# A change to a kernel

A Trainium2 kernel in raw Bass. Each change is traced through the code before it is run; then its result is given, and at the end why.

## The inputs

The reference program's inputs, by name, type and shape:

~~~text
L0_attn_x: float32 [4, 1024, 256]
L0_attn_conv_w: float32 [256, 1, 4]
L0_attn_conv_b: float32 [256]
L0_attn_Win: float32 [256, 80]
L0_attn_b_in: float32 [80]
L0_attn_Wout: float32 [16, 256]
L0_attn_b_out: float32 [256]
L0_attn_A_log: float32 [16]
L0_ffn_gate_w: float32 [8, 256]
L0_ffn_gate_b: float32 [8]
L0_ffn_w1: float32 [8, 256, 1024]
L0_ffn_b1: float32 [8, 1024]
L0_ffn_w2: float32 [8, 1024, 256]
L0_ffn_b2: float32 [8, 256]
L1_attn_a: float32 [64, 64]
L1_attn_b: float32 [64, 64]
L1_attn_c: float32 [64, 64]
L1_ffn_w_gate: float32 [704, 256]
L1_ffn_w_up: float32 [704, 256]
L1_ffn_w_down: float32 [256, 704]
~~~

## The kernel

This version passes the check below. Parts that the changes do not touch are left out, as marked.

~~~python
from contextlib import ExitStack
import concourse.bass as bass
from concourse import mybir
F32 = mybir.dt.float32
I32 = mybir.dt.int32
U32 = mybir.dt.uint32
ALU = mybir.AluOpType
ACT = mybir.ActivationFunctionType
AX_X = mybir.AxisListType.X
P = 128
B, L, D = 4, 1024, 256
TB = L // P
NT = B * TB
KT = D // P
LN_EPS = 1e-5
NS = 16
# ... lines 17 to 27 left out
NK, KD = 64, 64
CH = D // NK
UNITS = 2 * NT
HG = 4
LO_GROUPS = 8
LO_ACT = 4
PAIRS = NK // 2
QUAD = 8
BATCHES = PAIRS // QUAD
VROWS = P
VLAST = 511
SHIFTS = 3
CARRY = TB - 1
R_SIZE = 8320
FI = 704
FB = 16
FHALF = FI // 2
# ... lines 45 to 50 stand in the diff
LOWEST = -1e30
def build(nc, x, conv_w, conv_b, Win, b_in, Wout, b_out, A_log, gate_w, gate_b, w1, b1, w2, b2,
          ka, kb, kc, w_gate, w_up, w_down, out):
    ctx = ExitStack()
    with ctx:
        def sb(name, shape, dt=F32):
            return ctx.enter_context(nc.sbuf_tensor(name, shape, dt))
        def sem(name):
            return ctx.enter_context(nc.semaphore(name))
# ... lines 60 to 73 left out
        RAW = 2 * FT * D + KT * FI
        O_AT = W1_CUR + RAW + 2 * PAIRS * KD
        assert VROWS * (KD + 1) <= RAW + 2 * PAIRS * KD
        W1 = sb("W1", [P, O_AT + PAIRS * P])
        W2 = sb("W2", [P, E * HT * D])
        R = sb("R", [P, R_SIZE])
        X = sb("X", [P, NT, D])
        ident = sb("ident", [P, P])
        iota = sb("iota", [P, P])
        mv = sb("mv", [P, NT, 2])
        ve = sb("ve", [P, NT])
        rstd = sb("rstd", [P, NT])
# ... lines 86 to 108 left out
        Xf = X[:, :, :].rearrange("p i d -> p (i d)")
# ... lines 110 to 114 left out
        wq_w, wq_m = carve(Xf, at, FI), carve(Xf, at, FI)
        kprod = carve(Xf, [at[0] - 2 * FI], 8, KD)
        wq_max = carve(Xf, at, FI // FB)
        wq_scale, wq_inv = [kk[:, k * (FI // FB):(k + 1) * (FI // FB)] for k in range(2)]
# ... lines 119 to 158 left out
        before = carve(R, at, P)
# ... lines 160 to 207 left out
        hq = [carve(W1, at, FI) for _ in range(2)]
        hqT = carve(W1, at, FT, P)
        hq_w, hq_m = [[carve(W1, at, FI) for _ in range(2)] for _ in range(2)]
        qx_w, qx_m = [[carve(W1, at, D) for _ in range(2)] for _ in range(2)]
        hq_scale = [carve(W1, at, FI // FB) for _ in range(2)]
        qx_scale = [carve(W1, at, D // FB) for _ in range(2)]
        hq_inv, qx_inv = carve(W1, at, FI // FB), carve(W1, at, D // FB)
# ... lines 215 to 225 left out
        psum = [ctx.enter_context(nc.psum_tensor(f"bank{k}", [P, 2, 512], F32)) for k in range(4)]
        w1_cur = [W1[:, k * KT * H:(k + 1) * KT * H].rearrange("p (k n) -> p k n", k=KT) for k in range(2)]
        def bank(k):
            return psum[k // 2][:, k % 2, :]
        def step_rows(v, j):
            return v.rearrange("p (b j) -> p j b", j=TB)[:, j, :]
        S = {}
        def s(name):
            if name not in S:
                S[name] = sem(name)
            return S[name]
# ... lines 237 to 241 left out
        def _(sp):
            sp.dma_start(X[:, 0:4, :], x_tiles[:, 0:4, :]).then_inc(s("x_in0"), 16)
            for g in range(1, NT // 4):
                sp.dma_start(X[:, 4 * g:4 * g + 4, :], x_tiles[:, 4 * g:4 * g + 4, :]).then_inc(s(f"x_in{g}"), 16)
            sp.wait_ge(s("rows_clear"), 3)
            for b in range(B):
                own = slice(32 * b, 32 * b + NS)
# ... lines 249 to 256 left out
                sp.dma_start(woB[own, D * b:D * (b + 1)], Wout).then_inc(s("cols_in"), 16)
# ... lines 258 to 262 left out
            sp.dma_start(gbr, gate_b.rearrange("(a n) -> a n", a=1).broadcast_to([P, E])).then_inc(s("late_in"), 16)
# ... lines 264 to 281 left out
            sp.dma_start(B2, b2.rearrange("(a e) n -> a (e n)", a=1).broadcast_to([P, E * D])).then_inc(s("b2_in"), 16)
# ... lines 283 to 298 left out
            def load_direct(n):
                sp.wait_ge(s(f"t_stored{n}"), 16)
                sp.dma_start(T0[:, 2 * QUAD * n:2 * QUAD * (n + 1), :], t_rows[:, 2 * QUAD * n:2 * QUAD * (n + 1), :]).then_inc(s("operators_in"), 16)
# ... lines 302 to 311 left out
            def load_in(n):
                sp.dma_start(G[:, 2 * QUAD * n:2 * QUAD * (n + 1), :],
                             w_rows[2 * QUAD * n:2 * QUAD * (n + 1), :, :].rearrange("h t p -> t h p")).then_inc(s(f"g_in{n}"), 16)
# ... lines 315 to 317 left out
            for t in range(2, SLOT_TILES):
# ... lines 319 to 349 left out
                if t == 52:
# ... lines 351 to 354 left out
                    sp.dma_start(wgu[0][0:FLAST, FT - 1, :], w_gate[(FT - 1) * P:FI, :]).then_inc(s("wq_in"), 16)
                if t == 53:
                    sp.dma_start(wgu[1][:, 0:FT - 1, :], w_up[0:(FT - 1) * P, :].rearrange("(r p) n -> p r n", p=P)
                                 ).then_inc(s("wq_in"), 16)
                    sp.dma_start(wgu[1][0:FLAST, FT - 1, :], w_up[(FT - 1) * P:FI, :]).then_inc(s("wq_in"), 16)
# ... lines 360 to 365 left out
            sp.wait_ge(s("wq_ready"), 2 * FT + 2 * KT)
            sp.wait_ge(s("scattered0"), 16 * (SLOT_TILES // 2 + 1))
            sp.wait_ge(s("scattered1"), 16 * (SLOT_TILES // 2))
            for g in range(NT // 4):
                sp.dma_start(X[:, 4 * g:4 * g + 4, :], x2_tiles[:, 4 * g:4 * g + 4, :]).then_inc(s(f"x_in{g}"), 16)
            for n in range(1, BATCHES):
                load_in(n)
            with sp.Fori(0, NT) as i:
                sp.wait_ge(s("rows_done"), i + 1)
                sp.dma_start(out_tiles[:, bass.ds(i, 1), :], X[:, bass.ds(i, 1), :]).then_inc(s("stored"), 16)
            sp.wait_ge(s("stored"), 16 * NT)
        @block.gpsimd
        def _(pool):
            pool.sem_inc(s("y_free"), 2)
            nc.gpsimd.memset(ident[:, :], 0.0).then_inc(s("pool_step"), 1)
# ... lines 381 to 403 left out
            def roots(g, var, done, own):
                pool.wait_ge(s(var), g + 1)
                r, m = own(rstd), own(minus)
                nc.gpsimd.tensor_tensor(r, own(ve), neghalf[:, :], ALU.pow).then_inc(s(var + "_pow"), 1)
                pool.wait_ge(s(var + "_pow"), 2 * g + 1)
                nc.gpsimd.tensor_tensor(m, r, own(mv[:, :, 0]), ALU.mult).then_inc(s(var + "_pow"), 1)
# ... lines 410 to 426 left out
            def gather(t, k, own):
                nc.gpsimd.tensor_copy(gather_ids[k][:, :], table_id[:, bass.ds(t, 1)]).then_inc(s("gather_copied"), 1)
                pool.wait_ge(s("gather_copied"), own)
# ... lines 430 to 436 left out
            def scatter(t, k):
                pool.wait_ge(s("y_ready"), t + 1)
                pool.sem_inc(s("pool_passed"), 1)
                pool.indirect_dma_start(out=x2_rows, in_=y_out[k], in_offset=None, compute_op=ALU.add,
# ... lines 441 to 465 left out
            for g in range(NT // 4):
                roots(g, "ln2_var", "ln2_root", lambda v: v[:, 4 * g:4 * g + 4])
# ... lines 468 to 473 left out
            def root(i, k, var, used, ve_, mv_, rs_, nb_, done):
                pool.wait_ge(s(var), i + 1)
                if not isinstance(i, int) or i > 1:
# ... lines 477 to 480 left out
            def root3(i, k):
                root(i, k, "ln3_var", "ln3_applied", ve3, mv3, rs3, nb3, "ln3_root")
            def root4(i, k):
                root(i, k, "ln4_var", "rows_done", ve4, mv4, rs4, nb4, "ln4_root")
            def rounded(dst, w_, m_, scale, w):
                nb = w // FB
                blocks = lambda v: v.rearrange("p (b f) -> p b f", f=FB)
                link(nc.gpsimd.tensor_tensor(w_, w_, m_, ALU.subtract))
                return nc.gpsimd.tensor_tensor(blocks(dst), blocks(w_), scale.unsqueeze(2).broadcast_to([P, nb, FB]), ALU.mult)
            def round_x(i, k):
                pool.wait_ge(s("qx_summed"), i + 1)
                if not isinstance(i, int) or i > 1:
                    pool.wait_ge(s("qx_transposed"), i - 1)
                rounded(qx[k], qx_w[k], qx_m[k], qx_scale[k], D).then_inc(s("qx_ready"), 1)
            def round_h(i, k):
                pool.wait_ge(s("hq_summed"), i + 1)
                rounded(hq[k], hq_w[k], hq_m[k], hq_scale[k], FI).then_inc(s("hq_ready"), 1)
            def tile(i, k, ahead=4, behind=True):
                if ahead > 3:
# ... lines 500 to 515 stand in the diff
            with pool.Fori(4, NT - 5, 2) as i2:
                steps["base"] = (i2 - 4) * POOL_LINKS
                for k in range(2):
                    tile(i2 + k, k)
            assert steps["n"] - before_loop == 2 * POOL_LINKS
            steps["base"] = (NT - 4 - 4 - 2) * POOL_LINKS
            for i in range(NT - 4, NT):
                tile(i, i % 2, ahead=NT - 1 - i)
# ... lines 524 to 526 left out
        def _(act):
# ... lines 528 to 536 left out
            def x_cols_in(b):
                for jj in range(TB // 2):
                    act.wait_ge(s("x_transposed"), b * (TB // 2) + jj + 1)
                    nc.scalar.copy(xT[:, b, :, 1 + 256 * jj:257 + 256 * jj],
# ... lines 541 to 551 left out
            def rows_in(b, kind, row):
                nc.scalar.activation(row[32 * b:32 * b + 2 * NS, :],
                                     psum[1 + b % 2].rearrange("p a n -> p (a n)")[2 * NS * kind:2 * NS * (kind + 1), :],
# ... lines 555 to 567 left out
            for b in range(B):
# ... lines 569 to 574 left out
                if b == XC - 1:
                    act.wait_ge(s("gate_parts"), 1)
                    nc.scalar.copy(b1T[:, :], bank(0)[:, 0:E * HT])
                    nc.scalar.copy(woT.rearrange("p k n -> p (k n)"), bank(0)[:, E * HT:E * HT + 4 * NS]).then_inc(s("woT_ready"), 1)
            halves = [slice(h * (L // 2), (h + 1) * (L // 2)) for h in range(2)]
            for h, own in enumerate(halves):
                act.wait_ge(s("soft_arg"), h + 1)
                nc.scalar.activation(s_v[:, own], s_u[:, own], ACT.Exp).then_inc(s("act_step"), 1)
            for h, own in enumerate(halves):
                act.wait_ge(s("act_step"), h + 1)
                nc.scalar.activation(s_u[:, own], s_v[:, own], ACT.Ln, bias=1.0).then_inc(s("soft_log"), 1)
            for h, own in enumerate(halves):
                act.wait_ge(s("soft_plus"), h + 1)
                nc.scalar.activation(scanA[:, own], s_v[:, own], ACT.Exp, scale=a_neg).then_inc(s("Abar_ready"), 1)
            act.wait_ge(s("woG_done"), 1)
            for b in range(B):
                own = slice(32 * b, 32 * b + 2 * NS)
                last = nc.scalar.copy(woG[own, own], bank(0)[own, P:P + 2 * NS])
            last.then_inc(s("woG_ready"), 1)
            def logits_out(h):
                act.wait_ge(s("logits_y"), h + 1)
                nc.scalar.copy(lg[:, 512 * h:512 * h + 512], bank(6 + h)).then_inc(s("lg_ready"), 1)
            def ln_apply(g, root, done, tiles):
                act.wait_ge(s(root), g + 1)
                for j in tiles:
                    last = nc.scalar.activation(X[:, j, :], X[:, j, :], ACT.Identity, bias=minus[:, j:j + 1],
                                                scale=rstd[:, j:j + 1])
                last.then_inc(s(done), 1)
            for h in range(2):
                logits_out(h)
            for j in range(TB):
                ln_apply(j, "ln1_root", "x1_ready", range(j, NT, TB))
# ... lines 607 to 609 left out
            def place_hots(g):
                if g >= LO_GROUPS:
                    act.wait_ge(s("hot_used"), HG * (g - LO_GROUPS + 1))
                own = lo_group[g % LO_GROUPS]
                for u in range(HG):
                    i, c = u // 2, u % 2
                    nc.scalar.activation(own[:, i, c, :], iota[:, :], ACT.Square,
                                         bias=r_nlo[:, c, 2 * g + i:2 * g + i + 1]).then_inc(s("act_square"), 1)
                act.wait_ge(s("act_square"), HG * (g // LO_ACT + 1))
                for i in range(2):
                    tok = slice(2 * g + i, 2 * g + i + 1)
                    last = nc.scalar.activation(own[:, i, :, :], own[:, i, :, :], ACT.Relu, bias=r_tok[:, tok], scale=r_ntok[:, tok])
# ... lines 622 to 642 left out
            def x_cols(t, k):
                act.wait_ge(s("xg_used"), t + 1)
                if not isinstance(t, int) or t > 1:
                    act.wait_ge(s("h_done"), 2 * t - 2)
                nc.scalar.copy(xgT[k].rearrange("p k n -> p (k n)"), bank(0)[:, 0:D]).then_inc(s("xgT_ready"), 1)
# ... lines 648 to 668 left out
            for m in range(2):
                for k in range(KT):
                    act.wait_ge(s("wq_transposed"), n + 1)
                    n += 1
                    nc.scalar.copy(wguT[m][:, k, :], psum[1 + (n - 1) % 3].rearrange("p a n -> p (a n)")[:, 0:FI]
                                   ).then_inc(s("wqT_ready"), 1)
            for k in range(KT):
                act.wait_ge(s("wq_transposed"), n + 1)
                n += 1
                src = psum[1 + (n - 1) % 3].rearrange("p a (b n) -> p (a b) n", n=P)
# ... lines 679 to 685 stand in the diff
                        act.wait_ge(s("state_entered"), n + 1)
                    else:
                        act.wait_ge(s("state_done"), SHIFTS * n + m)
                    nc.scalar.copy(carried[m][n % 2].rearrange("p a q b j c -> p a (q b j c)"),
                                   psum[n % 2][:, :, 0:QUAD // 2 * B * CARRY * CH]).then_inc(s("state_read"), 1)
            def x_evac(i, k):
                act.wait_ge(s("qx_transposed"), i + 1)
                nc.scalar.copy(qxT[k].rearrange("p k n -> p (k n)"), bank(7)[:, D:2 * D]).then_inc(s("qxT_ready"), 1)
            def gate_silu(i):
                act.wait_ge(s("gate_done"), i + 1)
                if not isinstance(i, int) or i:
                    act.wait_ge(s("h_mul"), i)
                nc.scalar.activation(silu.rearrange("p (a n) -> p a n", a=2), psum[0][:, :, 0:FHALF],
                                     ACT.Silu).then_inc(s("silu_ready"), 1)
            def h_evac(i):
                act.wait_ge(s("hq_transposed"), 2 * i + 1)
                act.wait_ge(s("down_done"), i + 1)
                nc.scalar.copy(hqT[:, 0:4, :].rearrange("p k n -> p (k n)"), bank(6)).then_inc(s("hqT_ready"), 1)
# ... lines 704 to 709 stand in the diff
                act.wait_ge(s("ln3_root"), i + 1)
                nc.scalar.activation(rows(i), rows(i), ACT.Identity, bias=nb3[k], scale=rs3[k]).then_inc(s("ln3_applied"), 1)
            def out_apply(i, k):
                act.wait_ge(s("ln4_root"), i + 1)
                nc.scalar.activation(rows(i), rows(i), ACT.Identity, bias=nb4[k], scale=rs4[k]
                                     ).then_inc(s("rows_done"), 1)
            def tile(i, k, ahead=4, behind=2):
                if behind > 0:
                    h_evac(i - 1)
                if ahead > 0:
                    gate_silu(i + 1)
                if ahead > 1:
                    x_evac(i + 2, k)
                if ahead > 3:
                    in_apply(i + 4, k)
                if behind > 1:
                    out_apply(i - 2, k)
            for i in range(4):
                in_apply(i, i % 2)
                if i == 1:
                    x_evac(0, 0)
            gate_silu(0)
            x_evac(1, 1)
            for i in range(4):
                tile(i, i % 2, behind=i)
# ... lines 735 to 743 stand in the diff
                pe.sem_inc(s(name), 1)
            pe.wait_ge(s("ident_ready"), 1)
            def x_turned(b, lo=0, hi=TB // 2):
                for jj in range(lo, hi):
                    if jj % 2 == 0:
                        pe.wait_ge(s(f"x_in{(b * TB + 2 * jj) // 4}"), 16)
# ... lines 750 to 752 left out
                    for k in range(KT):
                        for j in range(2):
                            last = nc.tensor.transpose(bank(jj % 2)[:, 256 * k + P * j:256 * k + P * j + P],
                                                       X[:, b * TB + 2 * jj + j, k * P:(k + 1) * P], ident[:, :])
                    last.then_inc(s("x_transposed"), 1)
            def gate_turned():
# ... lines 759 to 762 left out
                for k in range(KT):
                    last = nc.tensor.transpose(bank(6)[:, k * E:(k + 1) * E], gwr[0:E, k * P:(k + 1) * P], ident[0:E, 0:E])
# ... lines 765 to 774 left out
            def parts_turned():
# ... lines 776 to 778 left out
                nc.tensor.transpose(bank(0)[:, 0:E * HT], b1r[0:E * HT, :], ident[0:E * HT, 0:E * HT])
                for k in range(KT):
                    at_ = E * HT + 2 * NS * k
                    last = nc.tensor.transpose(bank(0)[:, at_:at_ + 2 * NS], woB[0:2 * NS, k * P:(k + 1) * P], ident[0:2 * NS, 0:2 * NS])
# ... lines 783 to 790 left out
            def project(b):
# ... lines 792 to 796 left out
                for h in range(2):
                    for k in range(KT):
                        last = nc.tensor.matmul(psum[1 + b % 2][0:WIDE, h, :], w96[:, k, :], xc[:, b % XC, k, 512 * h:512 * h + 512],
# ... lines 800 to 863 left out
            nc.tensor.transpose(bank(3)[:, 0:TAB], r_places, ident[0:TAB, 0:TAB]).then_inc(s("places_turned"), 1)
# ... lines 865 to 896 left out
            def tile(t, q, landed, loads):
                k = q % 2
                e = expert(t)
                up(t + 1, 1 - k, loads)
                pe.wait_ge(s(f"gathered{(q + 2) % XRING}"), landed)
                pe.wait_ge(s("xgT_ready"), t + 2)
                for kt in range(KT):
                    last = nc.tensor.transpose(bank(0)[:, P * kt:P * kt + P],
                                               xg[(q + 2) % XRING][:, P * kt:P * kt + P], ident[:, :])
                last.then_inc(s("xg_used"), 1)
                down(t, k, e)
# ... lines 908 to 916 left out
            for m in range(2):
                for k in range(KT):
                    if n >= 3:
                        pe.wait_ge(s("wqT_ready"), n - 2)
                    elif n == 0:
                        pe.wait_ge(s("wq_ready"), 2 * FT + 2 * KT)
                    for r in range(FT):
                        w = P if r < FT - 1 else FLAST
                        last = nc.tensor.transpose(psum[1 + n % 3].rearrange("p a n -> p (a n)")[:, P * r:P * r + w],
                                                   wgu[m][0:w, r, k * P:(k + 1) * P], ident[0:w, 0:w])
                    last.then_inc(s("wq_transposed"), 1)
                    n += 1
            for k in range(KT):
                pe.wait_ge(s("wqT_ready"), n - 2)
                for r in range(FT):
                    w = P if r < FT - 1 else FLAST
                    last = nc.tensor.transpose(psum[1 + n % 3].rearrange("p a n -> p (a n)")[0:w, P * r:P * r + P],
                                               wdn[:, k, P * r:P * r + w], ident[:, :])
                last.then_inc(s("wq_transposed"), 1)
                n += 1
            def channels(n, q, par):
                h = (n * QUAD + q) * 2 + par
                return h, X4[:, :, :, h * CH:(h + 1) * CH]
            def state(n, q):
                a, r = q // (QUAD // 2), q % (QUAD // 2)
                return psum[n % 2][:, a, r * B * CARRY * CH:(r + 1) * B * CARRY * CH].rearrange(
                    "p (b j c) -> p b j c", b=B, j=CARRY)
            def held(m, n, q):
                return carried[m][n % 2][:, q // (QUAD // 2), q % (QUAD // 2), :, :, :]
            def rows_out(par, q):
                return psum[2 + par][:, q // (QUAD // 2), :].rearrange(
                    "p (b j q c) -> p b j q c", b=B, j=TB, q=QUAD // 2)[:, :, :, q % (QUAD // 2), :]
            def enter(n):
                pe.wait_ge(s(f"g_in{n}"), 16)
                for q in range(QUAD):
                    for par in range(2):
                        h, xs = channels(n, q, par)
                        last = nc.tensor.matmul(state(n, q)[par * KD:(par + 1) * KD], G[:, h, :], xs[:, :, 0:CARRY, :],
                                                start=(q % (QUAD // 2) == 0), stop=False, skip_group_check=True)
                last.then_inc(s("state_entered"), 1)
            def carry(n, m):
                d = 1 << m
                pe.wait_ge(s("state_read"), (SHIFTS + 1) * n + m + 1)
                for q in range(QUAD):
                    for par in range(2):
                        ps = slice(par * KD, (par + 1) * KD)
                        last = nc.tensor.matmul(state(n, q)[ps, :, d:CARRY, :], Vm[m][ps, n * QUAD + q, :],
# ... lines 964 to 1009 stand in the diff
                    pe.wait_ge(s("qxT_ready"), i)
                if not isinstance(i, int) or i > 2:
                    pe.wait_ge(s("hqT_ready"), 2 * i - 4)
                for kt in range(KT):
                    last = nc.tensor.transpose(bank(7)[:, D + P * kt:D + P * kt + P], qx[k][:, P * kt:P * kt + P], ident[:, :])
                last.then_inc(s("qx_transposed"), 1)
            def gate_up(i, k):
                pe.wait_ge(s("qxT_ready"), i + 1)
                later = not isinstance(i, int) or i > 0
                if later:
                    pe.wait_ge(s("silu_ready"), i)
                for m, done in enumerate(("gate_done", "up_done")):
                    if m == 1 and later:
                        pe.wait_ge(s("h_mul"), i)
                    for half in range(2):
                        for kt in range(KT):
                            last = nc.tensor.matmul(psum[m][:, half, 0:FHALF], qxT[k][:, kt, :],
                                                    wguT[m][:, kt, FHALF * half:FHALF * half + FHALF],
# ... lines 1028 to 1037 stand in the diff
                    w = P if r < FT - 1 else FLAST
                    last = nc.tensor.transpose(psum[3].rearrange("p a n -> p (a n)")[0:w, P * r:P * r + P],
# ... lines 1040 to 1059 stand in the diff
                if ahead > 1:
                    qx_cols(i + 2, k)
# ... lines 1062 to 1067 stand in the diff
            for i in range(4):
                tile(i, i % 2, behind=i > 0)
            with pe.Fori(4, NT - 3, 2) as i2:
                for k in range(2):
                    tile(i2 + k, k)
            for i in range(NT - 2, NT + 1):
                tile(i, i % 2, ahead=NT - 1 - i)
        @block.vector
        def _(dve):
# ... lines 1077 to 1086 left out
            link(V.tensor_reduce(ksum[0:E, 4:5], gwr[0:E, :], AX_X, ALU.add))
            link(V.tensor_scalar(ksum[0:E, 4:5], ksum[0:E, 4:5], 1.0 / D, None, ALU.mult))
            V.tensor_scalar(gwr[0:E, :], gwr[0:E, :], ksum[0:E, 4:5], None, ALU.subtract).then_inc(s("gw_centred"), 1)
            link(V.tensor_reduce(ksum[:, 0:1], kar, AX_X, ALU.add, apply_absolute_value=True))
# ... lines 1091 to 1097 left out
            link(V.copy_predicated(a_1, kmask.bitcast(I32).broadcast_to([P, KD]), kanorm))
# ... lines 1099 to 1107 left out
            for k in range(KT):
                last = V.tensor_tensor(wide[:, k, 1:3, 0:NS], pair[:, k, :, :, 0], pair[:, k, :, :, 1], ALU.add)
            link(last)
            V.tensor_scalar(w96[:, :, 2 * NS:], w96[:, :, 2 * NS:], 0.5, None, ALU.mult).then_inc(s("w96_ready"), 1)
            def convolve(b):
                m = b % XC
                dve.wait_ge(s("first_tap"), KT * (b + 1))
                for tap in range(1, TAPS):
                    for k in range(KT):
                        last = V.scalar_tensor_tensor(out=xc[:, m, k, 0:L - 1], in0=xT[:, b, k, tap:tap + L - 1],
                                                      scalar=cw[:, k, tap:tap + 1], in1=xc[:, m, k, 0:L - 1],
                                                      op0=ALU.mult, op1=ALU.add)
# ... lines 1120 to 1128 left out
            link(V.tensor_reduce(at_bias, ident[:, :].rearrange("p (b n) -> p n b", n=2 * NS)[:, NS, :], AX_X, ALU.add))
            V.tensor_copy(b_rows[:, 0:1], b_cols[:, 0:1])
            V.tensor_tensor(b_rows[:, 1:2], b_cols[:, 1:2], b_cols[:, 2:3], ALU.add)
            link(V.tensor_tensor(b_rows[:, 2:3], b_cols[:, 3:4], b_cols[:, 4:5], ALU.add))
            link(V.tensor_scalar(b_rows[:, 1:3], b_rows[:, 1:3], 0.5, None, ALU.mult))
            V.tensor_tensor(b_rows[:, 2:3], b_rows[:, 2:3], at_bias, ALU.add).then_inc(s("rows_bias"), 1)
# ... lines 1135 to 1138 left out
            link(V.tensor_tensor(a_safe, a_neg, a_small, ALU.subtract))
# ... lines 1140 to 1142 left out
            def rows_late(b, kind, row):
                V.tensor_scalar(row[32 * b:32 * b + 2 * NS, :],
                                psum[1 + b % 2].rearrange("p a n -> p (a n)")[2 * NS * kind:2 * NS * (kind + 1), :],
                                b_rows[2 * NS * kind:2 * NS * (kind + 1), kind:kind + 1], None, ALU.add).then_inc(s("rowC_in"), 1)
# ... lines 1147 to 1161 left out
            for h, own in enumerate(halves):
# ... lines 1163 to 1174 left out
                V.tensor_tensor(scanC[:, own], scanC[:, own], rowC[:, own], ALU.mult).then_inc(s("scanC_ready"), 1)
            def ln_var(tiles, own, done):
# ... lines 1177 to 1182 left out
                V.tensor_scalar(own(ve), own(mv[:, :, 1]), LN_EPS, None, ALU.add).then_inc(s(done), 1)
            def ln1_in(j):
                dve.wait_ge(s("y1_done"), j + 1)
                ins = V.tensor_tensor(X4[:, :, j, :], X4[:, :, j, :],
# ... lines 1187 to 1207 left out
            V.tensor_tensor(te(r_p), te(r_p), bt(r_red[:, 0, :]), ALU.subtract).then_inc(s("centered"), 1)
# ... lines 1209 to 1222 left out
            V.tensor_tensor_scan(r_exc, r_reset.rearrange("p e t -> p (e t)"), r_p2, 0.0, ALU.mult, ALU.add).then_inc(s("picked"), 1)
# ... lines 1224 to 1245 left out
            def expert_of(e):
# ... lines 1247 to 1249 left out
                elif e < E - 1:
                    V.scalar_tensor_tensor(out=r_tx[:, e % 2, :], in0=iota[:, 0:TAB], scalar=r_e[:, 1, e:e + 1],
                                           in1=r_tx[:, 1 - e % 2, :], op0=ALU.is_ge, op1=ALU.add).then_inc(s("expert_step"), 1)
                else:
                    V.tensor_copy(tile_expert[:, :], r_tx[0:1, (E - 2) % 2, :]).then_inc(s("experts_ready"), 1)
            numbers = lambda n: iota[:, 0:n].unsqueeze(1).unsqueeze(1).broadcast_to([P, 2, 2, n])
            places = lambda v, g, n: v[:, :, 2 * g:2 * g + 2].rearrange("p c i -> p i c").unsqueeze(3).broadcast_to([P, 2, 2, n])
# ... lines 1257 to 1269 left out
            V.scalar_tensor_tensor(out=table_id[:, :], in0=tab, scalar=-1.0, in1=r_tf[:, 1, :], op0=ALU.add, op1=ALU.add
                                   ).then_inc(s("table_ready"), 1)
            def v_steps(lo, hi):
                for r in range(lo, min(hi, VLAST)):
# ... lines 1274 to 1282 left out
                    V.scalar_tensor_tensor(out=vw[:, then, 1:], in0=a_1, scalar=vw[:, now, KD:KD + 1],
                                           in1=vw[:, now, 0:KD], op0=ALU.mult, op1=ALU.add).then_inc(s("v_step"), 1)
            def taps(c):
                dve.wait_ge(s("v_step"), 8 * c + 8)
                link(V.tensor_tensor(kprod, vw[:, 8 * c:8 * c + 8, 1:], c_1.unsqueeze(1).broadcast_to([P, 8, KD]), ALU.mult))
                V.tensor_reduce(kk[:, 8 * c:8 * c + 8], kprod, AX_X, ALU.add).then_inc(s("kk_done"), 1)
            def y_bias(t, k, e):
                dve.wait_ge(s("y_done"), t + 3)
                dve.wait_ge(s("y_free"), t + 1)
                V.tensor_tensor(y_out[k], bank(6)[:, 0:D], B2[:, bass.ds(e * D, D)], ALU.add).then_inc(s("y_biased"), 1)
# ... lines 1293 to 1296 left out
            def quantize(dst, src, n, w):
                nb = w // FB
                blocks = lambda v: v.rearrange("p (b f) -> p b f", f=FB)
                each = lambda v: v[0:n, 0:nb].unsqueeze(2).broadcast_to([n, nb, FB])
                ww, mm = wq_w[0:n, 0:w], wq_m[0:n, 0:w]
                q_max, q_scale, q_inv = wq_max, wq_scale, wq_inv
                link(V.tensor_reduce(q_max[0:n, 0:nb], blocks(src), AX_X, ALU.max, apply_absolute_value=True))
                link(V.tensor_scalar(q_scale[0:n, 0:nb], q_max[0:n, 0:nb], 1.0 / 6.0, 1e-12, ALU.mult, ALU.max))
                link(V.reciprocal(q_inv[0:n, 0:nb], q_scale[0:n, 0:nb]))
                link(V.scalar_tensor_tensor(out=blocks(ww), in0=blocks(src), scalar=BELOW, in1=each(q_inv),
# ... lines 1307 to 1309 left out
                link(V.tensor_tensor(ww, ww, mm, ALU.add))
                link(V.tensor_tensor(ww, ww, mm, ALU.subtract))
                return V.tensor_tensor(blocks(dst), blocks(ww), each(q_scale), ALU.mult)
            prep = [(wgu[m][0:(P if r < FT - 1 else FLAST), r, :], P if r < FT - 1 else FLAST, D)
                    for m in range(2) for r in range(FT)] + [(wdn[:, k, FHALF * a:FHALF * (a + 1)], P, FHALF) for k in range(KT) for a in range(2)]
            dve.wait_ge(s("late_in"), 16 * 5)
            for t in range(SLOT_TILES):
# ... lines 1317 to 1319 left out
                elif t < 48:
                    v_steps(12 * t - 64, 12 * t - 52)
                elif t >= SLOT_TILES - 1 - len(prep) and t < SLOT_TILES - 1:
                    g = t - (SLOT_TILES - 1 - len(prep))
                    if g == 0:
                        dve.wait_ge(s("wq_in"), 16 * 5)
                    piece, n, w = prep[g]
                    quantize(piece, piece, n, w).then_inc(s("wq_ready"), 1)
                    dve.wait_ge(s("wq_ready"), g + 1)
                y_bias(t, t % 2, expert(t))
# ... lines 1330 to 1341 stand in the diff
            for n in range(BATCHES):
                dve.wait_ge(s("conv_done"), n + 1)
                add_conv(n, 0, NT if n < BATCHES - 1 else FIRST)
            dve.wait_ge(s("conv_read"), 4 * BATCHES)
            scope["sem"], chain[0] = "tile_step", 0
            STEPS_Q = 16
            def rows(i):
                return Xf[:, bass.ds(i * D, D)] if not isinstance(i, int) else Xf[:, i * D:(i + 1) * D]
            def passed():
                dve.sem_inc(s("dve_passed"), 1)
            def step(ins):
                chain[0] += 1
                ins.then_inc(s(scope["sem"]), 1)
                return chain[0]
            def after(n):
                dve.wait_ge(s(scope["sem"]), scope["base"] + n)
            def variance_step(j, n, i, st, mv_, ve_, k, done):
# ... lines 1359 to 1362 left out
                if j == 0:
                    return step(V.bn_stats(st, rows(i)))
                if j == 1:
                    return step(V.bn_aggr(mv_[k], st))
                V.tensor_scalar(ve_[k], mv_[k][:, 1:2], LN_EPS, None, ALU.add).then_inc(s(done), 1)
            def blocks_step(j, n, src, w_, m_, scale, inv, w, done):
                nb = w // FB
                blocks = lambda v: v.rearrange("p (b f) -> p b f", f=FB)
                if j == 0:
                    passed()
                    return step(V.tensor_reduce(inv, blocks(src), AX_X, ALU.max, apply_absolute_value=True))
                after(n)
                if j == 1:
                    return step(V.tensor_scalar(scale, inv, 1.0 / 6.0, 1e-12, ALU.mult, ALU.max))
                if j == 2:
                    return step(V.reciprocal(inv, scale))
                if j == 3:
                    return step(V.scalar_tensor_tensor(out=blocks(w_), in0=blocks(src), scalar=BELOW,
                                                       in1=inv.unsqueeze(2).broadcast_to([P, nb, FB]),
                                                       op0=ALU.mult, op1=ALU.mult))
                if j == 4:
                    return step(V.tensor_scalar(m_.bitcast(I32), w_.bitcast(I32), 0x7F800000, None, ALU.bitwise_and))
                if j == 5:
                    return step(V.tensor_scalar(m_, m_, 1.0, 1.5 * 2.0 ** 22, ALU.max, ALU.mult))
                V.tensor_tensor(w_, w_, m_, ALU.add).then_inc(s(done), 1)
            def in_var(i, k):
                if not isinstance(i, int) or i > 1:
                    dve.wait_ge(s("ln3_root"), i - 1)
                return i, st3, mv3, ve3, k, "ln3_var"
            def x_blocks(i, k):
                dve.wait_ge(s("ln3_applied"), i + 1)
                if not isinstance(i, int) or i > 1:
                    dve.wait_ge(s("qx_ready"), i - 1)
                return rows(i), qx_w[k], qx_m[k], qx_scale[k], qx_inv, D, "qx_summed"
            def h_blocks(i, k):
                if not isinstance(i, int) or i > 1:
                    dve.wait_ge(s("hq_ready"), i - 1)
                return hq[k], hq_w[k], hq_m[k], hq_scale[k], hq_inv, FI, "hq_summed"
            def h_product(i, k):
                dve.wait_ge(s("silu_ready"), i + 1)
                dve.wait_ge(s("up_done"), i + 1)
                if not isinstance(i, int) or i > 1:
                    dve.wait_ge(s("hq_transposed"), 2 * i - 2)
                halves = lambda v: v.rearrange("p (a n) -> p a n", a=2)
                V.tensor_tensor(halves(hq[k]), halves(silu), psum[1][:, :, 0:FHALF], ALU.mult).then_inc(s("h_mul"), 1)
            def add_down(i, k):
                dve.wait_ge(s("down_done"), i + 2)
                V.tensor_tensor(rows(i), rows(i), bank(4 + k)[:, 0:D], ALU.add).then_inc(s("down_read"), 1)
# ... lines 1411 to 1417 stand in the diff
                    v = in_var(i + 4, k)
                    nv = variance_step(0, nv, *v)
                dve.wait_ge(s("h_mul"), i + 1)
                h, x = h_blocks(i, k), x_blocks(i + 3, 1 - k) if ahead > 2 else None
                for j in range(7):
                    nh = blocks_step(j, nh, *h)
                    if x:
# ... lines 1425 to 1449 stand in the diff
            before_loop = chain[0]
            with dve.Fori(4, NT - 5, 2) as i2:
                scope["base"] = (i2 - 4) * STEPS_Q
                for k in range(2):
                    tile(i2 + k, k)
# ... lines 1455 to 1468 stand in the diff
_INS = ['L0_attn_x', 'L0_attn_conv_w', 'L0_attn_conv_b', 'L0_attn_Win', 'L0_attn_b_in', 'L0_attn_Wout',
        'L0_attn_b_out', 'L0_attn_A_log', 'L0_ffn_gate_w', 'L0_ffn_gate_b', 'L0_ffn_w1', 'L0_ffn_b1',
        'L0_ffn_w2', 'L0_ffn_b2', 'L1_attn_a', 'L1_attn_b', 'L1_attn_c', 'L1_ffn_w_gate', 'L1_ffn_w_up',
        'L1_ffn_w_down']
_OUTS = [((B, L, D), 'float32')]
def kernel(**inputs):
    import numpy as np
    import concourse.bacc as bacc
# ... lines 1477 to 1488 left out
~~~

## The check

Each version is built for the chip and then run in the instruction-level simulator with its race detector on. The run must end, and the outputs must be finite and agree with the reference within bounds. A version can fail by a data race, a semaphore race, a deadlock, NaN or inf, wrong values, a read of memory that it has not written, or a refusal by the build. The simulator fills memory that was never written with NaN and refuses most reads of bytes that still belong to an earlier tile.

## Change 1, to the kernel above

~~~diff
--- before.py
+++ after.py
@@ -45,6 +45,8 @@
 FT = -(-FI // P)
 FLAST = FI - (FT - 1) * P
 FIRST = 4
+HSPLIT = 3 * P
+LN2_ACT = (3, 4, 3, 4, 3, 4, 3, 2)
 RINT = 1.5 * 2.0 ** 23
 BELOW = 1.0 - 2.0 ** -24
 A_EPS = 1e-4
@@ -500,16 +502,20 @@
                     root3(i + 4, k)
                 if ahead > 0:
                     round_h(i, k)
+                else:
+                    pool.wait_ge(s("hq_summed"), i + 1)
+                    cols = lambda v, f=1: v[:, 0:HSPLIT // f]
+                    rounded(cols(hq[k]), cols(hq_w[k]), cols(hq_m[k]), cols(hq_scale[k], FB), HSPLIT).then_inc(s("hq_ready"), 1)
                 if ahead > 2:
                     round_x(i + 3, 1 - k)
                 if behind:
                     root4(i - 2, k)
-            for i in range(2):
+            for i in range(3):
                 root3(i, i % 2)
             for i in range(3):
                 round_x(i, i % 2)
-                if i < 2:
-                    root3(i + 2, i % 2)
+                if i == 0:
+                    root3(3, 1)
             for i in range(4):
                 tile(i, i % 2, behind=i > 1)
             before_loop = steps["n"]
@@ -679,7 +685,7 @@
                 nc.scalar.copy(wdnT[:, 0:FT - 1, k * P:(k + 1) * P], src[:, 0:FT - 1, :])
                 nc.scalar.copy(wdnT[0:FLAST, FT - 1, k * P:(k + 1) * P], src[0:FLAST, FT - 1, :]).then_inc(s("wqT_ready"), 1)
             for g in range(NT // 4):
-                ln_apply(g, "ln2_root", "x2_ready", range(4 * g, 4 * g + 4))
+                ln_apply(g, "ln2_root", "x2_ready", range(4 * g, 4 * g + LN2_ACT[g]))
             for n in range(BATCHES):
                 for m in range(SHIFTS + 1):
                     if m == 0:
@@ -704,6 +710,13 @@
                 act.wait_ge(s("hq_transposed"), 2 * i + 2)
                 nc.scalar.copy(hqT[:, 4, :], bank(7)[:, 0:P])
                 nc.scalar.copy(hqT[0:FLAST, FT - 1, :], bank(7)[0:FLAST, P:2 * P]).then_inc(s("hqT_ready"), 1)
+            def h_evac_last(i):
+                act.wait_ge(s("hq_transposed"), 2 * i + 1)
+                act.wait_ge(s("down_done"), i + 1)
+                nc.scalar.copy(hqT[:, 0:3, :].rearrange("p k n -> p (k n)"), bank(6)[:, 0:3 * P]).then_inc(s("hqT_ready"), 1)
+                act.wait_ge(s("hq_transposed"), 2 * i + 2)
+                nc.scalar.copy(hqT[:, 3:5, :].rearrange("p k n -> p (k n)"), bank(7)[:, 0:2 * P])
+                nc.scalar.copy(hqT[0:FLAST, FT - 1, :], bank(7)[0:FLAST, 2 * P:3 * P]).then_inc(s("hqT_ready"), 1)
             def rows(i):
                 return Xf[:, bass.ds(i * D, D)] if not isinstance(i, int) else Xf[:, i * D:(i + 1) * D]
             def in_apply(i, k):
@@ -735,9 +748,11 @@
             with act.Fori(4, NT - 5, 2) as i2:
                 for k in range(2):
                     tile(i2 + k, k)
-            for i in range(NT - 4, NT + 1):
-                tile(i, i % 2, ahead=NT - 1 - i)
-            out_apply(NT - 1, 1)
+            for i in range(NT - 4, NT):
+                tile(i, i % 2, ahead=NT - 1 - i, behind=2 if i < NT - 1 else 1)
+            h_evac_last(NT - 1)
+            for i in range(NT - 3, NT):
+                out_apply(i, i % 2)
         @block.tensor
         def _(pe):
             for name in PE_CREDITS:
@@ -964,46 +979,45 @@
                                                 held(m, n, q)[ps, :, 0:CARRY - d, :],
                                                 start=False, stop=(m == SHIFTS - 1), skip_group_check=True)
                 last.then_inc(s("state_done"), 1)
-            def direct(n, a):
-                if n:
-                    pe.wait_ge(s("conv_read"), 4 * (n - 1) + 2 * a + 2)
-                for q in range(a * (QUAD // 2), (a + 1) * (QUAD // 2)):
+            def direct(n, lo, hi):
+                for q in range(lo, hi):
+                    if n and q % (QUAD // 2) == 0:
+                        pe.wait_ge(s("conv_read"), 4 * (n - 1) + 2 * (q // (QUAD // 2)) + 2)
                     for par in range(2):
                         h, xs = channels(n, q, par)
                         nc.tensor.matmul(rows_out(par, q), T0[:, h, :], xs,
                                          start=(q % (QUAD // 2) == 0), stop=False, skip_group_check=True)
-            def leave(n):
+            def leave(n, lo, hi):
                 pe.wait_ge(s("state_read"), (SHIFTS + 1) * (n + 1))
-                for q in range(QUAD):
+                for q in range(lo, hi):
                     for par in range(2):
                         ps = slice(par * KD, (par + 1) * KD)
                         last = nc.tensor.matmul(rows_out(par, q)[:, :, 1:TB, :], O[ps, n * QUAD + q, :],
                                                 held(SHIFTS, n, q)[ps], start=False, stop=True, skip_group_check=True)
-                last.then_inc(s("conv_done"), 1)
+                if hi == QUAD:
+                    last.then_inc(s("conv_done"), 1)
             pe.wait_ge(s("operators_in"), 16 * (BATCHES + 4 + 4 * SHIFTS))
             pe.wait_ge(s("xgT_ready"), SLOT_TILES + 1)
             pe.wait_ge(s("wqT_ready"), n)
             pe.wait_ge(s("x2_ready"), NT // 4)
+            pe.wait_ge(s("x2_ready_too"), 5)
             enter(0)
             for b in range(BATCHES):
                 if b == 0:
-                    direct(0, 0)
+                    direct(0, 0, 1)
                 carry(b, 0)
                 if b == 0:
-                    direct(0, 1)
+                    direct(0, 1, 2)
                 else:
-                    leave(b - 1)
+                    leave(b - 1, 0, QUAD if b < BATCHES - 1 else QUAD // 2)
                 carry(b, 1)
                 if b + 1 < BATCHES:
                     enter(b + 1)
                 else:
-                    direct(b, 0)
+                    leave(b - 1, QUAD // 2, QUAD)
                 carry(b, 2)
-                if 0 < b < BATCHES - 1:
-                    direct(b, 0)
-                if b > 0:
-                    direct(b, 1)
-            leave(BATCHES - 1)
+                direct(b, 2 if b == 0 else 0, QUAD)
+            leave(BATCHES - 1, 0, QUAD)
             def qx_cols(i, k):
                 pe.wait_ge(s("qx_ready"), i + 1)
                 if not isinstance(i, int) or i:
@@ -1028,10 +1042,7 @@
                                                     start=(kt == 0), stop=(kt == KT - 1))
                     last.then_inc(s(done), 1)
             def hq_cols(i, k):
-                if isinstance(i, int) and i == NT - 1:
-                    pe.wait_ge(s("hq_last"), 1)
-                else:
-                    pe.wait_ge(s("hq_ready"), i + 1)
+                pe.wait_ge(s("hq_ready"), i + 1)
                 for r in range(FT):
                     if r == 4:
                         pe.wait_ge(s("qxT_ready"), min(i + 3, NT) if isinstance(i, int) else i + 3)
@@ -1040,20 +1051,33 @@
                                                hq[k][:, P * r:P * r + w], ident[:, :])
                     if r in (3, FT - 1):
                         last.then_inc(s("hq_transposed"), 1)
+            def hq_cols_last(i, k):
+                for r in range(FT):
+                    if r == 0:
+                        pe.wait_ge(s("hq_ready"), i + 1)
+                    elif r == 3:
+                        pe.wait_ge(s("hq_last"), 1)
+                    w = P if r < FT - 1 else FLAST
+                    last = nc.tensor.transpose(bank(6 + r // 3)[0:w, P * (r % 3):P * (r % 3) + P],
+                                               hq[k][:, P * r:P * r + w], ident[:, :])
+                    if r % 3 == 2:
+                        last.then_inc(s("hq_transposed"), 1)
             def down_q(i, k):
                 for r in range(FT):
                     if r == 0:
                         pe.wait_ge(s("hqT_ready"), 2 * i + 1)
                         if not isinstance(i, int) or i > 1:
                             pe.wait_ge(s("down_read"), i - 1)
-                    elif r == 4:
+                    elif r == (3 if isinstance(i, int) and i == NT - 1 else 4):
                         pe.wait_ge(s("hqT_ready"), 2 * i + 2)
                     w = P if r < FT - 1 else FLAST
                     last = nc.tensor.matmul(bank(4 + k)[:, 0:D], hqT[0:w, r, :], wdnT[0:w, r, :],
                                             start=(r == 0), stop=(r == FT - 1))
                 last.then_inc(s("down_done"), 1)
             def tile(i, k, ahead=2, behind=True):
-                if behind:
+                if behind and ahead < 0:
+                    hq_cols_last(i - 1, 1 - k)
+                elif behind:
                     hq_cols(i - 1, 1 - k)
                 if ahead > 0:
                     gate_up(i + 1, 1 - k)
@@ -1062,6 +1086,7 @@
                 if behind:
                     down_q(i - 1, 1 - k)
             pe.wait_ge(s("wqT_ready"), n)
+            pe.wait_ge(s("conv_read"), 4 * BATCHES + 1)
             qx_cols(0, 0)
             gate_up(0, 0)
             qx_cols(1, 1)
@@ -1330,12 +1355,20 @@
             def ln2_in(g):
                 dve.wait_ge(s(f"x_in{g}"), 32)
                 ln_var(range(4 * g, 4 * g + 4), lambda v: v[:, 4 * g:4 * g + 4], "ln2_var")
+            def ln2_apply(g):
+                dve.wait_ge(s("ln2_root"), g + 1)
+                for i in range(4 * g + LN2_ACT[g], 4 * g + 4):
+                    last = V.tensor_scalar(X[:, i, :], X[:, i, :], mv[:, i, 0:1], rstd[:, i:i + 1], ALU.subtract, ALU.mult)
+                if LN2_ACT[g] < 4:
+                    last.then_inc(s("x2_ready_too"), 1)
             for g in range(NT // 4):
                 ln2_in(g)
+                if g:
+                    ln2_apply(g - 1)
+            ln2_apply(NT // 4 - 1)
             xs = Xf.rearrange("p (i n a q r c) -> p n r a i q c", i=NT, n=BATCHES, a=2, r=2, c=CH)
-            def add_conv(n, lo, hi):
-                for a in range(2):
-                    for par in range(2):
+            def add_conv(n, lo, hi, parts=((0, 0), (0, 1), (1, 0), (1, 1))):
+                for a, par in parts:
                         own = xs[:, n, par, a][:, lo:hi]
                         V.tensor_tensor(own, own, psum[2 + par][:, a, :].rearrange("p (i q c) -> p i q c", i=NT, c=CH)[:, lo:hi], ALU.add
                                         ).then_inc(s("conv_read"), 1)
@@ -1411,7 +1444,7 @@
             def out_var(i, k):
                 dve.wait_ge(s("down_read"), i + 1)
                 return i, st4, mv4, ve4, k, "ln4_var"
-            def tile(i, k, ahead=4, behind=True, last=False):
+            def tile(i, k, ahead=4, behind=True):
                 h_product(i, k)
                 nh = nx = nv = 0
                 if ahead > 3:
@@ -1425,25 +1458,26 @@
                         nx = blocks_step(j, nx, *x)
                     if ahead > 3 and j < 2:
                         nv = variance_step(j + 1, nv, *v)
-                    if behind and not last and j == 2:
+                    if behind and j == 2:
                         add_down(i - 2, k)
-                    if behind and not last and j == 3:
+                    if behind and j == 3:
                         v = out_var(i - 2, k)
-                    if behind and not last and 3 <= j < 6:
+                    if behind and 3 <= j < 6:
                         nv = variance_step(j - 3, nv, *v)
             def variance(v):
                 n = 0
                 for j in range(3):
                     n = variance_step(j, n, *v)
-            for i in range(2):
+            for i in range(3):
                 variance(in_var(i, i % 2))
-            add_conv(BATCHES - 1, FIRST, NT)
+            add_conv(BATCHES - 1, FIRST, NT, ((1, 1),))
             for i in range(3):
                 n, x = 0, x_blocks(i, i % 2)
                 for j in range(7):
                     n = blocks_step(j, n, *x)
-                if i < 2:
-                    variance(in_var(i + 2, i % 2))
+                if i == 0:
+                    variance(in_var(3, 1))
+                    add_conv(BATCHES - 1, FIRST, NT, ((0, 0), (0, 1), (1, 0)))
             dve.wait_ge(s("conv_read"), 4 * (BATCHES + 1))
             for i in range(4):
                 tile(i, i % 2, behind=i > 1)
@@ -1455,14 +1489,23 @@
             assert chain[0] - before_loop == 2 * STEPS_Q, chain[0] - before_loop
             scope["base"] = (NT - 4 - 4 - 2) * STEPS_Q
             for i in range(NT - 4, NT):
-                tile(i, i % 2, ahead=NT - 1 - i, last=i == NT - 1)
+                if i < NT - 1:
+                    tile(i, i % 2, ahead=NT - 1 - i)
             k = (NT - 1) % 2
-            dve.wait_ge(s("hq_summed"), NT)
-            n = step(V.tensor_tensor(hq_w[k], hq_w[k], hq_m[k], ALU.subtract))
+            h_product(NT - 1, k)
+            dve.wait_ge(s("h_mul"), NT)
+            h_blocks(NT - 1, k)
+            for lo, hi in ((0, HSPLIT), (HSPLIT, FI)):
+                cols = lambda v, f=1: v[:, lo // f:hi // f]
+                n, h = 0, (cols(hq[k]), cols(hq_w[k]), cols(hq_m[k]), cols(hq_scale[k], FB), cols(hq_inv, FB), hi - lo, "hq_summed")
+                for j in range(7):
+                    n = blocks_step(j, n, *h)
+            dve.wait_ge(s("hq_summed"), NT + 1)
+            n = step(V.tensor_tensor(cols(hq_w[k]), cols(hq_w[k]), cols(hq_m[k]), ALU.subtract))
             after(n)
             blocks = lambda v: v.rearrange("p (b f) -> p b f", f=FB)
-            V.tensor_tensor(blocks(hq[k]), blocks(hq_w[k]), hq_scale[k].unsqueeze(2).broadcast_to([P, FI // FB, FB]), ALU.mult
-                            ).then_inc(s("hq_last"), 1)
+            V.tensor_tensor(blocks(cols(hq[k])), blocks(cols(hq_w[k])),
+                            cols(hq_scale[k], FB).unsqueeze(2).broadcast_to([P, (FI - HSPLIT) // FB, FB]), ALU.mult).then_inc(s("hq_last"), 1)
             for i in range(NT - 3, NT):
                 add_down(i, i % 2)
                 variance(out_var(i, i % 2))
~~~

### Trace

1. Hunks in order.
 - Constants `HSPLIT = 384` and `LN2_ACT`.
 - Pool: tile 31 now rounds columns 0:384 of `hq[1]`, and `root3` is reordered.
 - ACT: LN2 rows shortened, `h_evac_last` added (banks 6, 7, `hqT`), tail regrouped.
 - PE: `direct`/`leave` split and moved (banks 4-7), `x2_ready_too` ≥ 5, `conv_read` ≥ 17, `hq_cols` simplified, `hq_cols_last` added, `down_q` wait moved.
 - DVE: `ln2_apply`, `add_conv` parts, prologue order, last tile quantised in two column ranges.

2. LN2 split. ACT takes `LN2_ACT[g]` rows and DVE the rest. Entries below 4 are g = 0, 2, 4, 6, 7, so `x2_ready_too` reaches exactly 5. ACT always has at least 2 rows, so `x2_ready` reaches 8. For g = 1 the DVE range is empty and `last` is not touched. For g = 7, ACT does rows 28, 29 and DVE rows 30, 31. DVE computes (x − mean)·rstd from two fp32 [P,1] scalars, which is legal. Could `rstd` or `mv` be unready? `dve.wait_ge(s("ln2_root"), g + 1)` follows Pool's roots, which follow `ln2_var`. DVE issues `ln2_in(g)` before `ln2_apply(g-1)`, and Pool needs only `ln2_var`, so no cycle forms.

3. PE conv, batch 0. `direct(0,0,1)`, `direct(0,1,2)` and `direct(0,2,8)` cover q = 0..7 once. The starts at q = 0 and q = 4 each clear a bank before the other q of that bank. No `leave(0)` comes until b = 1.

4. Middle, b = 1: `carry(1,0)`, `leave(0,0,8)` gives `conv_done` 1, `carry(1,1)`, `enter(2)`, `carry(1,2)`, `direct(1,0,8)`. At q = 0 it waits `conv_read` ≥ 2 (parts (0,0), (0,1): banks 4, 6); at q = 4 it waits 4 (banks 5, 7). `add_conv(0)` needs only `conv_done` 1. `enter(2)` writes psum[0], whose state 0 was read: `leave(0)` waited `state_read` 4.

5. Last, b = 3: `leave(2,0,4)`, `carry(3,1)`, `leave(2,4,8)`. Is `conv_done` still raised? `if hi == QUAD` holds for the second call only, so the third increment comes after both halves. `direct(3,0,8)` then waits 10 and 12, both from `add_conv(2)`. `leave(3,0,8)` gives `conv_done` 4. `carried[m][1]` for n = 3 is written only after `enter(3)`, which PE issues after `leave(1)`. `carried[3][1]` additionally waits `state_done` 12. The buffers hold.

6. Prologue on DVE: variances 0, 1, 2, where `in_var(2)` waits `ln3_root` ≥ 1. Then part (1,1) over rows 4..31 gives `conv_read` 17, `x_blocks(0)`, variance 3 (waits `ln3_root` ≥ 2), the other three parts (18..20), and `x_blocks(1)`, `(2)`. Rows 0..3 had all four parts in the earlier loop, as FIRST = 4, so their statistics see finished rows.

7. Can PE's early transposes meet the late PSUM reads? `qx_cols(0)` writes bank 7, and psum[3][:,1] is that bank; the new `pe.wait_ge(s("conv_read"), 4 * BATCHES + 1)` covers exactly it. The late parts read banks 4, 6, 5. `gate_up(0)` and `gate_up(1)` write banks 0-3. `hq_cols(0)` (bank 6) and `down_q(0)` (bank 4) need `hq_ready` 1, which needs `h_mul`, issued after DVE's `conv_read` ≥ 20 wait. The 17th increment is always (1,1), since every increment is DVE's in its strict FIFO.

8. Prologue deadlock check. Pool: root3(0), (1), (2), where (2) waits `ln3_var` 3 and `ln3_applied` 1; round_x(0); root3(3), which waits `ln3_var` 4 and `ln3_applied` 2; round_x(1); round_x(2), which waits `qx_transposed` 1. ACT runs in_apply(0), in_apply(1), x_evac(0). That last needs round_x(0), which needs `qx_summed` 1 after `ln3_applied` 1. Variance 3 precedes nothing that x_evac(0) needs. Each wait is fed by an earlier item.

9. DVE tail. The loop runs tiles 28, 29, 30; tile 30 does add_down(28). Then `h_product(31,1)` waits `hq_transposed` 60, meaning tile 29 is done. `h_blocks` is called for its wait `hq_ready` ≥ 30, which frees `hq_w[1]`, `hq_m[1]`, `hq_scale[1]`. Range (0,384) has 24 blocks, (384,704) has 20 blocks with scale columns 24:44. The tuple's seven members match `blocks_step`'s parameters. `hq_summed` becomes 32, then 33. The step base is (32−10)·16 = 352; 24 looped tiles give 384 minus 32 unrolled, equal to it, and the chain goes on counting.

10. Does Pool collide with DVE on tile 31? Pool waits `hq_summed` ≥ 32 and touches `hq_w`, `hq_m`, `hq` columns 0:384 and scale 0:24. DVE's second range touches 384:704 and 24:44. `hq_inv` is DVE's alone. After the loop `lo, hi` stay (384, 704), so the late `cols` selects the right half, and the broadcast [P, 20, 16] fits. DVE waits `hq_summed` ≥ 33, then `after(n)` between subtract and multiply.

11. PE tail: tile(32) has ahead = −1, so it runs `hq_cols_last(31, 1)`. r = 0..2 read `hq` 0:384 after `hq_ready` 32, into bank 6. r = 3..5 read 384:704 after `hq_last`, into bank 7 columns 0:384. Were the banks free? `down_q(30)`, earlier on PE, waited `hqT_ready` 62, so ACT had evacuated both. Bank 7 columns 256:384 held the qx transposes; `gate_up(31)` waited `qxT_ready` 32. `hq_transposed` goes 63, 64.

12. `h_evac_last(31)` waits 63 and `down_done` 32. With one credit that value means down_q(30) is finished, so `hqT` is free. The add_down wait of i + 2 agrees with one credit, though the PE_CREDITS list is left out. It copies hqT 0:3 from bank 6, then 3:5 and [0:64, 5] from bank 7, matching the transposes' layout. While ACT reads bank 6, PE writes only bank 7. `down_q(31)` waits 64 at r = 3, the first row of the second copy.

13. Tail cycle? `down_q(31)` waits `down_read` 30, add_down(29), which DVE reaches after `hq_last` and which needs `down_done` 31 from down_q(29). Pool's root4(29) follows its round of tile 31, so it cannot block it. Its `ln4_var` 30 comes later from DVE, which needs no ln4 work for `hq_last`. ACT applies rows 29, 30, 31 after `h_evac_last`. root4(31), in left-out lines, would want `rows_done` 30, fed by out_apply(29). Nothing closes a ring.

14. The tail's outputs: out_apply runs 0..28 in tiles up to 30, then 29..31, so `rows_done` is 32, in order for SP. One new semaphore name is added; the total cannot be formed from the printed lines.

15. No fault found. The riskiest new access is `qx_cols(0)` writing bank 7 while conv reads are outstanding, closed by the `conv_read` ≥ 17 wait with (1,1) issued first. Next is the column-split last tile, closed by disjoint ranges and `hq_last`. The forecast is a pass, with residual risk in left-out lines.

Verdict before the run: it passes the check (chance of passing: 87 in 100).

### Result

The version failed with a data race.

~~~text
RaceCondition: Single-core race (core 0)
WRITE(W1) without proper synchronization with prior op READ(W1) which is Pool instruction #617, but this WRITE is only synchronized with Pool instructions through #615.
Prior Instruction I-1922 :  PL TensorScalarPtr out=[dt.float32@W1_set+12039:[[16768, 128], [1, 1]]] in=[dt.float32@W1_set+12035:[[16768, 128], [1, 1]], dt.float32@W1_set+12026:[[16768, 128], [1, 1]], -1] op0=AluOpType.mult reverse0=False op1=AluOpType.mult reverse1=False apply_transpose=False is_tensor_scalar_addr=False is_scalar_tensor_tensor=False is_tensor_tensor_scan=False negate_second_output=False  update:S[ln4_root]++1
Current Instruction I-9686 : DVE BNStatsAggregate out=[dt.float32@W1_set+12026:[[16768, 128], [1, 2]]] in=[dt.float32@W1_set+12046:[[16768, 128], [1, 6]]]  update:S[tile_step]++1
~~~

## Trying a fix

The race is a write after read on `mv4`. Pool #617 raises `ln4_root`, reading `mv4[k]` at W1+12026 to form `nb4[k]`; DVE's `bn_aggr` in `out_var(i, k)` rewrites it. `out_var` waits only `down_read`, so reuse relied on ACT. In the tail, `add_down(31)` waits `down_done`, hence `down_q(31)`, hence ACT's copy of `hqT`. Formerly `out_apply(29)`, which waits `ln4_root` 30, preceded that copy. The change moves it behind `h_evac_last(NT - 1)`, so the chain proves only Pool's round of tile 31, likely #615; `root4(29)`, #616 and #617, follows it. `out_var(29)` and `out_var(30)` stay covered by `out_apply(27)` and `out_apply(28)`. DVE must wait `ln4_root` >= i - 1 itself; that also protects `ve4` and keeps the new ACT order.

~~~diff
--- before.py
+++ after.py
@@ -1509,4 +1509,5 @@
             for i in range(NT - 3, NT):
                 add_down(i, i % 2)
+                dve.wait_ge(s("ln4_root"), i - 1)
                 variance(out_var(i, i % 2))
 _INS = ['L0_attn_x', 'L0_attn_conv_w', 'L0_attn_conv_b', 'L0_attn_Win', 'L0_attn_b_in', 'L0_attn_Wout',
~~~

Before `out_var(31)`, DVE now waits `ln4_root` 30, raised by `root4(29)`, the last reader of `mv4[1]` and `ve4[1]`. That root needs `ln4_var` 30, from `out_var(29)` earlier on DVE, and `rows_done` 28, from `out_apply(27)`, so no ring closes. All increments of `ln4_root` are Pool's in order, and no semaphore or space is added. The remaining risk is a fault hidden in the last rows or in left-out lines; it is small, since the message comes near the end. Chance of passing: 90 in 100.

The patched version passed the check.

The pass confirms that ordering the tail's `out_var` behind `ln4_root` suffices; it names no instruction pair, and it was not run on a chip. The patch cures the fault and keeps the change's tail order. Its waits at i = 29 and 30 repeat order that ACT already gave. The try's `rows_done` 28, part of the body of `root`, the place of `mv4` in `W1` and the one starting credit that makes `down_done` 33 mean `down_q(31)` rest on left-out lines. In earlier tiles `out_var` still relies on that indirect order; a wait inside it would also guard them.

## Why change 1 failed

The deciding rule comes from the Trainium skill's overview: engines run independently and are ordered only by semaphores. Before the change, ACT's program order carried `ln4_root` into its later signals. In the earlier tiles `silu_ready` still carries it: `h_product(i)` waits for `gate_silu(i)`, which follows `out_apply(i - 4)` on ACT, before DVE reaches `out_var(i - 2)`. A chip has the same unordered overwrite, and a late Pool read would give row tile 29 a wrong bias.

The trace in hindsight. Step 13 went wrong by omission, and step 15's "No fault found" is false because of it; step 14's count is true but does not test this order. Step 13 states "ACT applies rows 29, 30, 31 after `h_evac_last`" and tests that only for a cycle: "Nothing closes a ring." Neither step asks what the old place of `out_apply(29)` had ordered, nor lists who reuses `mv4[1]` and `ve4[1]`.

The printed code gives the hint. `in_var` has `dve.wait_ge(s("ln3_root"), i - 1)`, while `out_var` has no such wait on `ln4_root`, so its safety had to be indirect. Following `down_done` for `down_q(31)` back through `hqT_ready`, `h_evac_last` and `hq_last` or `hq_ready` never meets `ln4_root` 30. The patched version supplies that wait directly.

Step 8 also gives Pool's `root3(2)` a wait on `ln3_applied` 1, which rests on lines not printed. Other recounted numbers hold: base 352, `conv_read` 17, `hq_transposed` 63 and 64, `x2_ready_too` 5.

To carry over. When an engine's in-order work is regrouped so that an instruction with a wait moves behind one that signals, trace each later reuse of the memory that the wait had protected back through the signals, and check that some path, indirect or direct, still passes the completion of its earlier readers and writers.
